# A change to a kernel

A Trainium2 kernel in raw Bass. Each change is traced through the code before it is run; then its result is given, and at the end why.

## The inputs

The reference program's inputs, by name, type and shape:

~~~text
x: float32 [4, 512, 256]
ctx_2048: float32 [4, 1024, 512]
mask_S_fk1: float32 [512]
mask_S_fk0: float32 [512]
L0_xattn_Wq: float32 [256, 1024]
L0_xattn_Wk: float32 [512, 1024]
L0_xattn_Wv: float32 [512, 1024]
L0_xattn_Wo: float32 [1024, 256]
L0_xattn_bo: float32 [256]
L0_xattn_token_indices_A: int32 [2]
L0_xattn_token_indices_B: int32 [2]
L1_xattn_wq: float32 [256, 256]
L1_xattn_wk: float32 [512, 64]
L1_xattn_wv: float32 [512, 64]
L1_xattn_wo: float32 [256, 256]
L1_xattn_norm_w: float32 [256]
L2_xattn_Wq: float32 [256, 1024]
L2_xattn_Wk: float32 [512, 1024]
L2_xattn_Wv: float32 [512, 1024]
L2_xattn_Wo: float32 [1024, 256]
L2_xattn_bo: float32 [256]
L2_xattn_token_indices_A: int32 [2]
L2_xattn_token_indices_B: int32 [2]
L3_xattn_Wq: float32 [256, 1024]
L3_xattn_Wk: float32 [512, 1024]
L3_xattn_Wv: float32 [512, 1024]
L3_xattn_Wo: float32 [1024, 256]
L3_xattn_bo: float32 [256]
L3_xattn_token_indices_A: int32 [2]
L3_xattn_token_indices_B: int32 [2]
~~~

## The kernel

This version passes the check below. Parts that the changes do not touch are left out, as marked.

~~~python
from contextlib import ExitStack
import concourse.bass as bass
from concourse import mybir
ALU = mybir.AluOpType
ACT = mybir.ActivationFunctionType
F32 = mybir.dt.float32
F16 = mybir.dt.float16
I32 = mybir.dt.int32
AX_X = mybir.AxisListType.X
P = 128
B, TQ, C = 4, 512, 256
TK, CT = 1024, 512
CQ, CK, KT, QT = C // P, CT // P, TK // P, TQ // P
LAYERS, PAIRS, HD, GD = 4, 8, 64, 16
STARTS = (0, PAIRS * B, (PAIRS + 4) * B, (2 * PAIRS + 4) * B)
N = (3 * PAIRS + 4) * B
GROUPED = 1
G0, G1 = STARTS[1], STARTS[2]
# ... lines 19 to 21 left out
HALF = 512
RING = 6
STAGES = 4
SUPPRESS = 20.0
EPS = 1e-5
WS = 64.0
VS = 16.0
QS = HD ** -0.5 / WS
GQS = GD ** -0.5 / WS
WQ0, WK0, WV0 = 0, CQ * P, (CQ + CK) * P
GK0 = 2 * CQ * P
WCOLS = WV0 + CK * P
# ... lines 34 to 40 stand in the diff
def grouped(p):
    return G0 <= p < G1
def set_of(p):
    return p // B
def layer_of_set(w):
# ... lines 46 to 48 left out
def wides(p):
    return min(p, G0) + max(p - G1, 0)
def groups(p):
    return min(max(p - G0, 0), G1 - G0)
def units(p):
    return KT * wides(p) + 2 * KT * groups(p)
def queries(p):
    return wides(p) + 2 * groups(p)
def values_before(p):
    return 2 * wides(p) + 2 * min(groups(p), B)
# ... lines 59 to 66 left out
def owner(n):
    p = max(q for q in range(n // KT + 1) if units(q) <= n)
    return p, n - units(p)
# ... lines 70 to 77 left out
def block_bias(s, i):
    first = STARTS[3] - 2
# ... lines 80 to 82 left out
def early(p):
    return p < N and not any(grouped(q) for q in (p - 2, p - 1, p)) and p >= 1
def passes(s):
    places = [[] for _ in range(8)]
    p = s + 1
    if 0 <= p < N:
        for i, u in enumerate(range(1 if early(p) else 0, 8)):
            places[i].append((p, u))
    if early(s + 2):
        places[7].append((s + 2, 0))
    return places
def turned(s):
    return 0 <= s < N - 1 and not grouped(s) and not G0 - 3 <= s < G0
# ... lines 96 to 101 stand in the diff
            if (p, u) in units_there:
                return s, i, units_there.index((p, u))
def opens(p, u):
    s, i, n = place_of(p, u)
    return turned(s) and i % 2 == 0
def closes(p, u):
    s, i, n = place_of(p, u)
    return turned(s) and i % 2 == 1
def split_sums(p):
    return not grouped(p) and not G0 - 3 <= p < G0
def splits(p):
    return wides(p) - min(max(p - (G0 - 3), 0), 3)
def added(kt):
    return max(kt, 1)
def bank_users():
    users = []
    def then(kind, p, bank=None):
        users.append((kind, p, (1 - users[-1][2] if users else 0) if bank is None else bank))
    for s in range(-2, N):
        now, nxt, far, past = 0 <= s < N, 0 <= s + 1 < N, 0 <= s + 2 < N, 0 <= s - 1 < N
# ... lines 122 to 127 left out
        if turned(s):
            def opening(i, bank):
                for p, u in passes(s)[2 * i]:
                    then("mx", units(p) + u, bank)
# ... lines 132 to 135 left out
            if past:
                then("sum" if grouped(s - 1) else "pvb", s - 1, a)
            opening(1, 1 - a)
            if past:
                then("rb" if grouped(s - 1) else "sum", s - 1, a)
            if far:
                then("q0", s + 2, 1 - a)
                if a:
                    then("k0", s + 2, 1)
                then("k1", s + 2, 0)
            if nxt:
                then("v0", s + 1, 1)
            opening(2, 0)
# ... lines 149 to 160 stand in the diff
                then("bias", 2)
                then("bias", 3)
            if rms_batch(s) is not None:
                then("ms", rms_batch(s), 0)
                then("pvb", s - 1, 1)
                then("k0", s + 2, 1)
            else:
                if past:
                    then("sum" if grouped(s - 1) else "pvb", s - 1)
                if s == -1:
                    then("v0", s + 1)
                elif far:
# ... lines 173 to 254 left out
def reaches(eng, sem, value):
    if value > 0:
        eng.wait_ge(sem, value)
def build(nc, a, out):
    with ExitStack() as ctx:
        def sb(name, shape, dt):
            return ctx.enter_context(nc.sbuf_tensor(name, shape, dt))
        def sem(name):
            return ctx.enter_context(nc.semaphore(name))
# ... lines 264 to 281 left out
        v32 = sb("v32", [P, 2, KT, P], F32)
        pt = sb("pt", [P, RING, 2 * TQ], F32)
# ... lines 284 to 286 left out
        o_h = sb("o_h", [P, TQ], F16)
        o_l = sb("o_l", [P, TQ], F16)
        nmx = sb("nmx", [P, 2, QT, 2], F32)
        nm_w = sb("nm_w", [P, QT, 2, HD], F16)
        nmg = sb("nmg", [P, 2, QT, GH], F32)
        q_part = sb("q_part", [P, TQ], F16)
# ... lines 293 to 295 left out
        sq = sb("sq", [P, CQ, TQ], F32)
        v_rms = sb("v_rms", [P, TQ], F32)
        y_rms = sb("y_rms", [P, TQ], F32)
        iota = sb("iota_sb", [P, TK], F16)
        ident = sb("ident_sb", [P, P], F16)
# ... lines 301 to 307 stand in the diff
        stage = [place.rearrange("p a n -> p (a n)").rearrange("p (c k) -> p c k", c=CK)
                 for place in (pt[:, 0:2, :], pt[:, 2:4, :], pt[:, 4:6, :], acc[:])]
        tok_i = y_rms[:, 0:12].bitcast(I32).rearrange("p (w t) -> p w t", w=3)
        tok_w = v_rms[:, 0:12].rearrange("p (w t) -> p w t", w=3)
# ... lines 312 to 318 left out
        own_t = y_rms[:].bitcast(F16)
        other_t = v_rms[:].bitcast(F16)
        halves = sq[:].rearrange("p c t -> p (c t)").bitcast(F16)
        acc_h, acc_l = halves[:, 0:2 * TQ], halves[:, 2 * TQ:4 * TQ]
        ps_st = ctx.enter_context(nc.psum_tensor("ps_st", [P, 2, 2, TQ], F32))
        ps_sm = ctx.enter_context(nc.psum_tensor("ps_sm", [P, 2, HALF], F32))
# ... lines 325 to 328 left out
        s_ctx_in = [sem(f"s_ctx_in{i}") for i in range(STAGES)]
        s_ctx_h = sem("s_ctx_h")
        s_ctx_l = [sem(f"s_ctx_l{b}") for b in range(B)]
# ... lines 332 to 354 left out
        s_v = sem("s_v")
        s_v_sb = sem("s_v_sb")
# ... lines 357 to 363 left out
        s_exp = sem("s_exp")
        s_acc = sem("s_acc")
        s_pva = sem("s_pva")
        s_pva_sb = sem("s_pva_sb")
        s_pvb = sem("s_pvb")
# ... lines 369 to 389 left out
        s_pv = sem("s_pv")
        s_g_o = sem("s_g_o")
        s_ones = sem("s_ones")
        s_wv_in = sem("s_wv_in")
        s_wv_h = sem("s_wv_h")
# ... lines 395 to 400 stand in the diff
        s_end_sum = sem("s_end_sum")
        s_end_rinv = sem("s_end_rinv")
        s_end_o = sem("s_end_o")
        s_end_o_h = sem("s_end_o_h")
        s_end_o_l0 = sem("s_end_o_l0")
        s_end_o_l1 = sem("s_end_o_l1")
        end_pv, end_sum = ps_sm[:, 0], ps_sm[:, 1]
        end_out = ps_st[:, 0]
        order = bank_users()
        place = {(kind, p): bank for kind, p, bank in order}
        def bank(kind, p):
            return ps_j[:, place[kind, p], :]
        def values_of(p):
            b = batch_of(p)
# ... lines 415 to 420 stand in the diff
        def bias_in(n):
            return bank("bias", n) if n < 16 else ps_sm[:, 1]
        def heads_in(p, u):
            if not grouped(p) and p != G1 and opens(p, u):
                return ps_sm[:, 0], bank("mx", units(p) + u)
            if not grouped(p) and p != G1 and closes(p, u):
                return ps_sm[:, 1], ps_sm[:, 0]
            src = maxima_in(p, u)
            return src[:, 0], src[:, 1]
# ... lines 430 to 441 left out
        def _(sp):
            def load_ctx(n):
                b, half = n // 2, n % 2
                if n >= STAGES:
                    sp.wait_ge(s_ctx_l[(n - STAGES) // 2], n % 2 + 1)
                sp.dma_start(stage[n % STAGES], a["ctx_t"].rearrange("b (c p) k -> b p c k", p=P)
                             [b, :, :, half * HALF:(half + 1) * HALF]).then_inc(s_ctx_in[n % STAGES], 16)
            def load_w(w, first=0, last=3):
                layer, q = layer_of_set(w), w - STARTS[layer_of_set(w)] // B
                reaches(sp, s_w_l, w)
                if layer == GROUPED:
                    parts = ((WQ0, "wq", CQ, 2 * P),) + (((GK0, "wk", CK, P),) if q == 0 else ())
                else:
                    parts = ((WK0, "wk", CK, P), (WQ0, "wq", CQ, P), (WV0, "wv", CK, P))
# ... lines 456 to 464 left out
            def build_keys(p):
                g, b = groups(p) // B, batch_of(p)
                sp.wait_ge(s_k_l, values_before(G0 + b) + 2)
# ... lines 468 to 492 left out
            for dst, name in ((ident[:], "ident"), (bo[:], "bo"), (sel[:], "sel"), (unit[:], "unit")):
                sp.dma_start(dst, a[name]).then_inc(s_const, 16)
# ... lines 495 to 519 left out
            for b in range(B - 1):
                sp.wait_ge(s_x, 2 * (N - B + b) + 2)
                sp.dma_start(of_batch(x_out, b), of_batch(x32, b)).then_inc(s_done, 16)
            for c in range(CQ):
                sp.wait_ge(s_x, 2 * (N - 1) + c + 1)
# ... lines 525 to 527 left out
        def _(pool):
            G = nc.gpsimd
            def split_x_hi(layer, b):
# ... lines 531 to 536 left out
                G.tensor_scalar(of_batch(xh, b), of_batch(x32, b), 1.0, None, ALU.mult).then_inc(s_xs_h, 1)
            def split_x_lo(layer, b):
                pool.wait_ge(s_xs_h, B * WIDE.index(layer) + b + 1)
                G.tensor_tensor(of_batch(xl, b), of_batch(x32, b), of_batch(xh, b), ALU.subtract).then_inc(s_xs, 1)
# ... lines 541 to 549 left out
            def context_lo(n):
                pool.wait_ge(s_ctx_h, n + 1)
                keys = slice(n % 2 * HALF, (n % 2 + 1) * HALF)
                G.tensor_tensor(ctx_l[:, n // 2, :, keys], stage[n % STAGES], ctx_h[:, n // 2, :, keys],
                                ALU.subtract).then_inc(s_ctx_l[n // 2], 1)
            def normed_lo(b):
                pool.wait_ge(s_xn_h, b + 1)
                pool.wait_ge(s_q, queries(G0 - B + b + 1))
                G.tensor_tensor(of_batch(xl, b), sq[:], of_batch(xh, b), ALU.subtract).then_inc(s_xs, 1)
            def add(p, kt):
                n = units(p) + kt
                total = acc[:, p % 2, :]
                pool.wait_ge(s_exp, n + 1)
                if kt == 1:
                    if p == 1:
                        pool.wait_ge(s_ctx_l[3], 2)
# ... lines 566 to 576 stand in the diff
            def column_of_ones(p, half):
                pool.wait_ge(s_v_sb, values_before(p) + 1 + half)
                v = values_of(p)[:, half * 4:half * 4 + 4, :].rearrange("p k (g c) -> p k g c", c=GV)
                G.memset(v[:, :, :, GD:GD + 1], 1.0).then_inc(s_ones, 1)
            def normalize(p):
                if grouped(p):
                    pool.wait_ge(s_sum_sb, p + 1)
                else:
                    pool.wait_ge(s_rinv, 2 * wides(p) + 2)
                if grouped(p):
                    pool.wait_ge(s_g_o, groups(p) + 1)
                else:
                    pool.wait_ge(s_o_un, wides(p) + 1)
                o = o_un[:, p % 2, :]
                G.tensor_tensor(o, o, rinv[:], ALU.mult).then_inc(s_o, 1)
            def output_lo(p):
                pool.wait_ge(s_o_h, p + 1)
                reaches(pool, s_out, 2 * p)
                G.tensor_tensor(o_l[:], o_un[:, p % 2, :], o_h[:], ALU.subtract).then_inc(s_o_l, 1)
            def last_slot():
                q = N - 2
                sums_lo(q)
                for kt in range(1, 4):
                    n, total = units(N - 1) + kt, acc[:, (N - 1) % 2, :]
                    pool.wait_ge(s_exp, n + 1)
                    if kt == 1:
                        pool.wait_ge(s_sum, N - 2)
                        first = pt[:, (n - 1) % RING, :]
                    else:
                        pool.wait_ge(s_end_add_g, kt - 1)
                        first = total
                    G.tensor_tensor(total, first, pt[:, n % RING, :], ALU.add).then_inc(s_end_add_g, 1)
                normalize(q)
                output_lo(q)
                first = slice(0, TQ // 2)
# ... lines 612 to 614 left out
            for s in range(-2, N - 1):
                now, far, past = 0 <= s < N, 0 <= s + 2 < N, 0 <= s - 1
# ... lines 617 to 625 left out
                splitting = s >= 0 and far and layer_of(s + 2) != GROUPED and s + 2 - STARTS[layer_of(s + 2)] < B
# ... lines 627 to 632 left out
                if summing:
                    add(s, 1)
                    add(s, 2)
                if turned(s):
                    add(s, 3)
                if s == G0 + 1:
                    normed_lo(rms_batch(s))
# ... lines 640 to 645 stand in the diff
                    add(s, 4)
                if rms_batch(s) is not None and s <= G0:
                    normed_lo(rms_batch(s))
                if summing:
                    add(s, 5)
                    if s - STARTS[layer_of(s)] < B:
                        add_bo(layer_of(s), batch_of(s))
                    add(s, 6)
                    add(s, 7)
# ... lines 655 to 659 left out
        def _(pe):
            MM = nc.tensor.matmul
            filled = [0]
            def take(kind, p):
# ... lines 664 to 667 left out
                if earlier:
                    before, m, _ = earlier[-1]
                    if before == "pvb":
                        pe.wait_ge(s_o_un, wides(m) + 1)
                    elif before == "pv":
                        pe.wait_ge(s_g_o, groups(m) + 1)
                    elif before == "sum" and grouped(m):
                        pe.wait_ge(s_r_q, groups(m) + 1)
                    elif before in ("sum", "rb"):
                        pe.wait_ge(s_sum_sb, m + 1)
                    elif before == "ms" and m < 2:
                        pe.wait_ge(s_xn, m + 1)
                    elif before == "ms":
# ... lines 681 to 686 stand in the diff
                        pe.wait_ge(s_pva_sb, wides(m) + 1)
                    elif before in ("out0", "out1"):
                        pe.wait_ge(s_x, 2 * m + 1 + int(before[3]))
                    elif before in ("nm0", "nm1"):
                        if grouped(m):
                            pe.wait_ge(s_tile, 2 * groups(m) + 1 + int(before[2]))
                        else:
                            pe.wait_ge(s_ext_q, wides(m) + 1)
                    elif before == "bias":
                        pe.wait_ge(s_bias_sb, m + 1)
                    elif before == "mx":
                        pe.wait_ge(s_max, m + 1)
                    else:
                        pe.wait_ge(s_q_l, queries(m) + 1 + int(before[1]))
# ... lines 701 to 707 left out
            def project_k(p, half, part=None):
                b, r, w = batch_of(p), set_of(p) % 2, GK0 if grouped(p) else WK0
                keys = slice(half * HALF, (half + 1) * HALF)
                if part != 1:
                    pe.wait_ge(s_w_l, set_of(p) + 1)
                    pe.wait_ge(s_ctx_l[b], half + 1)
# ... lines 714 to 721 left out
            def project_q(p, tile):
# ... lines 723 to 725 left out
                dst = take(f"q{tile}", p)
# ... lines 727 to 729 left out
            def project_v(p, half, tiles=range(4)):
# ... lines 731 to 738 left out
                dst = bank(f"v{half}", p)
# ... lines 740 to 744 left out
                if 3 in tiles:
                    last.then_inc(s_v, 1)
            def project_out(p, c):
                pe.wait_ge(s_o_l, p + 1)
                pe.wait_ge(s_wo_l, set_of(p) + 1)
                dst = take(f"out{c}", p)
                cc = slice(c * P, (c + 1) * P)
                products(dst, [(wo_h[:, cc], wo_l[:, cc], o_h[:], o_l[:])]).then_inc(s_out, 1)
            def maxima(p, u):
# ... lines 754 to 758 left out
                else:
                    t, half = piece(u)
                    tile = 0
                    pe.wait_ge(s_k_h, values_before(p) + 1 + half)
                    pe.wait_ge(s_q_h, queries(p) + 1)
                if p == G0 and KT <= u < KT + 2:
                    pe.wait_ge(s_exp, units(G0))
                elif p == G1 + 1 and u == 0:
                    pe.wait_ge(s_exp, units(G1))
# ... lines 768 to 776 left out
                dst = heads_in(p, u)
                for h in range(2):
                    d = slice(h * HD, (h + 1) * HD)
                    if h and halved and closes(p, u) and place_of(p, u)[2] == 0:
                        pe.wait_ge(s_max_a, KT * wides(p) + u)
# ... lines 782 to 784 left out
            def rows_of_maxima(p, tile):
                pe.wait_ge(s_nm16, p + 1)
                dst = take(f"nm{tile}", p)
# ... lines 788 to 792 left out
            def scores(p, i):
                r, layer = p % 3, layer_of(p)
                reaches(pe, s_exp, units(p) + 2 * i)
                if i == 0:
# ... lines 797 to 799 left out
                    pe.wait_ge(s_k_l, values_before(p) + 2)
# ... lines 801 to 807 left out
                pe.wait_ge(s_ext_q, wides(p) + 1)
# ... lines 809 to 816 left out
            def extra_scores(p, i):
                reaches(pe, s_exp, units(p) + 2 * i)
                if i == 0:
                    if p == G1:
                        pe.wait_ge(s_max, units(p + 1))
                    pe.wait_ge(s_ext_q, wides(p) + 1)
# ... lines 823 to 828 left out
            def turned_scores(p, i):
                r = p % 3
                if i == 0:
                    pe.wait_ge(s_q_l, queries(p) + 1)
                    pe.wait_ge(s_k_l, values_before(p) + 2)
# ... lines 834 to 841 left out
            def group_scores(p, j):
# ... lines 843 to 845 left out
                else:
                    pe.wait_ge(s_exp, units(p) + j)
                if j < 2:
                    pe.wait_ge(s_tile, 2 * groups(p) + 1 + tile)
# ... lines 850 to 854 left out
            def group_attend(p, kt):
                pe.wait_ge(s_exp, units(p) + 2 * kt + 2)
# ... lines 857 to 859 left out
                g = groups(p) // B
                for h in range(GH):
                    rows = slice(h * GV, (h + 1) * GV)
                    last = MM(bank("pv", p)[rows, :], values_of(p)[:, kt, g * GV:(g + 1) * GV],
                              pt[:, (units(p) + 2 * kt + h // 2) % RING, h % 2 * TQ:(h % 2 + 1) * TQ],
                              start=kt == 0, stop=kt == KT - 1)
                last.then_inc(s_pv, 1)
            def attend(p, part):
                pe.wait_ge(s_exp, units(p) + 4 * part + 4)
                pe.wait_ge(s_v_sb, values_before(p) + 1 + part)
# ... lines 870 to 875 stand in the diff
                last.then_inc(s_pvb if part else s_pva, 1)
            def sums(p):
                if grouped(p):
                    pe.wait_ge(s_g_o, groups(p) + 1)
                    dst = take("sum", p)
                    for t in range(QT):
                        last = MM(dst[:, t * GH:(t + 1) * GH], o_un[:, p % 2, t * P:(t + 1) * P], sel[:], start=True,
# ... lines 883 to 885 left out
                if split_sums(p):
                    pe.wait_ge(s_acc_l, splits(p) + 1)
                    dst = take("sum", p)
# ... lines 889 to 894 left out
                pe.wait_ge(s_acc, ADDS * (wides(p) + 1))
                dst = take("sum", p)
# ... lines 897 to 900 left out
            def rows_of_reciprocals(p):
                pe.wait_ge(s_r_x, groups(p) + 1)
                dst = take("rb", p)
# ... lines 904 to 906 left out
            def mean_squares(b):
                pe.wait_ge(s_sq, b + 1)
                dst = take("ms", b)
# ... lines 910 to 920 left out
            def wide_slot(s):
                now, nxt, far, past = 0 <= s < N, 0 <= s + 1 < N, 0 <= s + 2 < N, 0 <= s - 1 < N
# ... lines 923 to 986 left out
            def turned_slot(s):
                nxt, far, past = s + 1 < N, s + 2 < N, 0 <= s - 1
                places = iter(passes(s))
                def score_block(i):
                    extra_scores(s, i)
                    opening, n = next(places), block_bias(s, i)
# ... lines 993 to 1015 left out
                if far:
                    project_q(s + 2, 0)
                    if not splits_x(s):
                        project_k(s + 2, 0)
                    project_k(s + 2, 1)
                if nxt:
                    project_v(s + 1, 0)
                score_block(2)
# ... lines 1024 to 1036 stand in the diff
                maxima(s, 9)
                attend(s - 1, 1)
                maxima(s, 10)
                maxima(s, 11)
                project_k(s + 2, 0, 0)
# ... lines 1042 to 1049 left out
            def group_slot(s):
                first, last = s == G0, s == G1 - 1
# ... lines 1052 to 1121 left out
            def last_attend(*tiles):
                p = N - 1
                for kt in tiles:
                    pe.wait_ge(s_exp, units(p) + kt + 1)
                    pe.wait_ge(s_v_sb, values_before(p) + 1 + kt // 4)
# ... lines 1127 to 1129 left out
                    last.then_inc(s_end_pv, 1)
            def last_sums():
                pe.wait_ge(s_end_add_g, 3)
# ... lines 1133 to 1139 left out
            def last_slot():
# ... lines 1141 to 1147 left out
                pe.wait_ge(s_max, units(N))
# ... lines 1149 to 1176 left out
        def _(act):
            A = nc.scalar.activation
# ... lines 1179 to 1183 left out
            def context_hi(n):
                act.wait_ge(s_ctx_in[n % STAGES], 16 * (1 + n // STAGES))
                keys = slice(n % 2 * HALF, (n % 2 + 1) * HALF)
                A(ctx_h[:, n // 2, :, keys], stage[n % STAGES], ACT.Copy).then_inc(s_ctx_h, 1)
            def weights_hi(w):
                r = w % 2
                act.wait_ge(s_w_in, 16 * loads_before(w + 1))
                if w >= 2:
                    act.wait_ge(s_v, values_before(B * (w - 1)))
                    act.wait_ge(s_k, values_before(B * (w - 1)))
                    act.wait_ge(s_q, queries(B * (w - 1)))
                    if w == G1 // B + 1:
                        act.wait_ge(s_kb, 16 * builds_before(G1))
# ... lines 1197 to 1204 left out
                else:
                    A(w_h[:, r], w_raw[:], ACT.Copy, scale=WS).then_inc(s_w_h, 1)
            def group_values_hi():
                act.wait_ge(s_wv_in, 16)
                A(wv_h, wv_raw, ACT.Copy, scale=WS).then_inc(s_wv_h, 1)
            def wo_hi(w):
                act.wait_ge(s_wo_in, 16 * (w + 1))
                reaches(act, s_out, 2 * B * w)
                A(wo_h[:], wo_raw[:], ACT.Copy, scale=WS).then_inc(s_wo_h, 1)
            def keys_hi(p, half):
                r, keys = p % 3, slice(half * HALF, (half + 1) * HALF)
                act.wait_ge(s_k, values_before(p) + 1 + half)
                reaches(act, s_st, units(p - 2))
                if grouped(p):
                    A(k_h[:, r, keys], bank(f"k{half}", p), ACT.Copy, scale=flags[:, FLAG_GK:FLAG_GK + 1]
                      ).then_inc(s_k_h, 1)
                else:
                    A(k_h[:, r, keys], bank(f"k{half}", p), ACT.Copy, scale=1 / WS).then_inc(s_k_h, 1)
            def queries_hi(p, tile=0):
                act.wait_ge(s_q, queries(p) + 1 + tile)
                if grouped(p):
                    act.wait_ge(s_q_l, queries(p) + tile)
                    A(q_part[:], bank(f"q{tile}", p), ACT.Copy, scale=flags[:, FLAG_GQ:FLAG_GQ + 1]).then_inc(s_q_h, 1)
                else:
                    reaches(act, s_st, units(p - 2))
                    A(q_h[:, p % 3, :], bank("q0", p), ACT.Copy, scale=QS).then_inc(s_q_h, 1)
            def values(p, half):
                act.wait_ge(s_v, values_before(p) + 1 + half)
                if grouped(p) and batch_of(p) >= 2:
                    act.wait_ge(s_sum, p - 3)
                elif grouped(p):
                    act.wait_ge(s_pvb if half else s_pva, wides(p - 2) + 1)
                elif G1 <= p < G1 + 2:
# ... lines 1238 to 1262 stand in the diff
                if p == G1:
                    act.wait_ge(s_xs, 2 * B)
                A(acc_h, acc[:, p % 2, :], ACT.Copy).then_inc(s_acc_h, 1)
            def sums_out(p):
                if grouped(p):
                    act.wait_ge(s_rb, groups(p) + 1)
                    A(rinv[:], bank("rb", p), ACT.Copy).then_inc(s_sum_sb, 1)
                    return
                act.wait_ge(s_sum, p + 1)
                reaches(act, s_o, p)
                A(rinv[:], bank("sum", p), ACT.Copy).then_inc(s_sum_sb, 1)
            def reciprocals_out(p):
                act.wait_ge(s_r_q, groups(p) + 1)
# ... lines 1276 to 1278 left out
            def first_half_out(p):
                act.wait_ge(s_pva, wides(p) + 1)
                reaches(act, s_o_l, p - 1)
                A(o_un[:, p % 2, :], bank("pva", p), ACT.Copy).then_inc(s_pva_sb, 1)
            def group_out(p):
                act.wait_ge(s_pv, KT * (groups(p) + 1))
                reaches(act, s_o_l, p - 1)
                A(o_un[:, p % 2, :], bank("pv", p), ACT.Copy).then_inc(s_g_o, 1)
            def columns_of_maxima(p):
                reaches(act, s_nm, queries(p))
                if grouped(p):
                    act.wait_ge(s_comb, groups(p) + 1)
                    act.wait_ge(s_st, units(G0))
                    A(nmg_w.rearrange("p t h n -> p (t h) n"),
                      nmg_min.unsqueeze(2).broadcast_to([P, QT * GH, HD]), ACT.Copy).then_inc(s_nm16, 1)
                else:
                    act.wait_ge(s_max, units(p) + KT)
# ... lines 1296 to 1298 left out
            def output_hi(p):
                act.wait_ge(s_o, p + 1)
                reaches(act, s_out, 2 * p)
                A(o_h[:], o_un[:, p % 2, :], ACT.Copy).then_inc(s_o_h, 1)
            def squares(b):
# ... lines 1304 to 1306 left out
                A(sq[:], of_batch(x32, b), ACT.Square, scale=C ** -0.5).then_inc(s_sq, 1)
            def root_mean_squares(b):
                act.wait_ge(s_ms, b + 1)
                reaches(act, s_xn, b)
                if b >= 2:
                    A(v_rms[:], bank("ms", b), ACT.Copy).then_inc(s_ms_sb, 1)
                    act.wait_ge(s_ms_sb, b - 1)
                link(A(y_rms[:], means_of(b), ACT.Ln, bias=flags[:, FLAG_EPS:FLAG_EPS + 1]))
                A(y_rms[:], y_rms[:], ACT.Exp, scale=-0.5).then_inc(s_rsqrt, 1)
            def normed_hi(b):
                act.wait_ge(s_xn, b + 1)
                act.wait_ge(s_q, queries(G0 - B + b + 1))
                A(of_batch(xh, b), sq[:], ACT.Copy).then_inc(s_xn_h, 1)
            def bias_out(n):
                w, (t, half) = n // 8, piece(n % 8)
                act.wait_ge(s_bias, n + 1)
                if WIDE[w] == 2:
                    act.wait_ge(s_v, values_before(G0 + B))
                elif WIDE[w] == 3:
                    act.wait_ge(s_max, units(STARTS[3] - 1) + n % 8 + 1)
                A(bias_m[:, t, half * HALF:(half + 1) * HALF], bias_in(n), ACT.Copy).then_inc(s_bias_sb, 1)
            for dst, name in ((tok_i, "tokens"), (mask_t, "masks"), (flags[:], "flags"), (iota[:], "iota"),
                              (norm_w[:], "norm_w")):
                act.dma_start(dst, a[name]).then_inc(s_early, 16)
            def split_x_hi(b):
                act.wait_ge(s_x_in[b], 16)
                A(of_batch(xh, b), of_batch(x32, b), ACT.Copy).then_inc(s_xs_h, 1)
# ... lines 1334 to 1337 left out
            def wide_slot(s):
                now, nxt, far, past = 0 <= s < N, 0 <= s + 1 < N, 0 <= s + 2 < N, 0 <= s - 1 < N
# ... lines 1340 to 1342 left out
                def bias(*parts):
# ... lines 1344 to 1404 left out
                if nxt and has_values(s + 1):
# ... lines 1406 to 1411 left out
                if s == -2:
                    act.wait_ge(s_early, 16 * N_EARLY)
                    act.wait_ge(s_init, 1)
                    bias(0, 1)
                if now and s % B == 0:
# ... lines 1417 to 1422 stand in the diff
                def exponentials_of(i):
                    if i < 3:
                        block_bias_out(i)
                    exponentials(s, 2 * i)
# ... lines 1427 to 1432 stand in the diff
                if far and splits_x(s):
                    keys_hi(s + 2, 0)
                if grouped(s - 1):
                    reciprocals_out(s - 1)
                exponentials_of(1)
                if past:
# ... lines 1439 to 1449 stand in the diff
                if s % B == 0 and set_of(s) + 1 < N // B:
                    weights_hi(set_of(s) + 1)
                first_half_out(s)
                block_bias_out(3)
# ... lines 1454 to 1459 stand in the diff
                    wo_hi(set_of(s))
            def group_slot(s):
                first, last = s == G0, s == G1 - 1
                if first:
                    keys_hi(s + 2, 0)
# ... lines 1465 to 1467 left out
                for i in range(20 if last else 16):
                    if first:
# ... lines 1470 to 1531 left out
            def last_slot():
# ... lines 1533 to 1544 left out
                for half in range(2):
                    cols = slice(half * (TQ // 2), (half + 1) * (TQ // 2))
                    act.wait_ge(s_end_o, half + 1)
                    A(o_h[:, cols], o_un[:, p % 2, cols], ACT.Copy).then_inc(s_end_o_h, 1)
# ... lines 1549 to 1557 left out
        def _(dve):
            V = nc.vector
# ... lines 1560 to 1564 left out
            def split_lo(dst, src, scale, hi):
                return V.scalar_tensor_tensor(dst, src, scale, hi, ALU.mult, ALU.subtract)
            def flag(i):
                return flags[:, i:i + 1]
            def context_lo(n):
                dve.wait_ge(s_ctx_h, n + 1)
                keys = slice(n % 2 * HALF, (n % 2 + 1) * HALF)
                V.tensor_tensor(ctx_l[:, n // 2, :, keys], stage[n % STAGES], ctx_h[:, n // 2, :, keys],
                                ALU.subtract).then_inc(s_ctx_l[n // 2], 1)
            def weights_lo(w):
# ... lines 1575 to 1584 left out
                else:
                    split_lo(w_l[:, r], w_raw[:], WS, w_h[:, r]).then_inc(s_w_l, 1)
            def group_values_lo():
                dve.wait_ge(s_wv_h, 1)
                split_lo(wv_l, wv_raw, WS, wv_h).then_inc(s_wv_l, 1)
            def wo_lo(w):
                dve.wait_ge(s_wo_h, w + 1)
                split_lo(wo_l[:], wo_raw[:], WS, wo_h[:]).then_inc(s_wo_l, 1)
# ... lines 1593 to 1618 left out
            def keys_lo(p, half):
                r, keys = p % 3, slice(half * HALF, (half + 1) * HALF)
                dve.wait_ge(s_k_h, values_before(p) + 1 + half)
                if G1 <= p < G1 + 3:
                    dve.wait_ge(s_kb, 16 * builds_before(G1))
                to = all_keys(batch_of(p), half) if grouped(p) else k_l[:, r, keys]
                split_lo(to, bank(f"k{half}", p), 1 / WS, k_h[:, r, keys]).then_inc(s_k_l, 1)
            def queries_lo(p, tile=0):
                dve.wait_ge(s_q_h, queries(p) + 1 + tile)
                if grouped(p):
                    dve.wait_ge(s_st, units(p - 2))
                    split_lo(queries_in(p, tile), bank(f"q{tile}", p), GQS, q_part[:]).then_inc(s_q_l, 1)
                else:
                    split_lo(q_l[:, p % 3, :], bank("q0", p), QS, q_h[:, p % 3, :]).then_inc(s_q_l, 1)
# ... lines 1633 to 1653 left out
            def both_halves(p):
                dve.wait_ge(s_max, units(p + 1))
                dve.wait_ge(s_nm16, p)
                V.tensor_reduce(nmg_min, nmg[:].rearrange("p a t h -> p (t h) a"), AX_X, ALU.min
                                ).then_inc(s_comb, 1)
            def group_rows(p, tile):
                dve.wait_ge(s_nm, queries(p) + 1 + tile)
                q = queries_in(p, tile)
                V.scalar_tensor_tensor(q, bank(f"nm{tile}", p), flag(FLAG_GM), q, ALU.mult, ALU.add).then_inc(s_tile, 1)
            def extra_rows(p):
                dve.wait_ge(s_nm, queries(p) + 1)
# ... lines 1665 to 1670 stand in the diff
                o = o_un[:, p % 2, :]
                V.tensor_tensor(o, bank("pvb", p), o, ALU.add).then_inc(s_o_un, 1)
            def reciprocal_by_query(p):
                dve.wait_ge(s_sum, p + 1)
                V.reciprocal(r_q[:], bank("sum", p)[:, 0:QT * GH]).then_inc(s_r_q, 1)
            def reciprocal(p, part):
                dve.wait_ge(s_sum_sb, p + 1)
                r = rinv[:, part * 256:(part + 1) * 256]
                V.reciprocal(r, r).then_inc(s_rinv, 1)
            def add_out(p, c):
                dve.wait_ge(s_out, 2 * p + c + 1)
                reaches(dve, s_x, 2 * (p - B) + c + 1)
                if layer_of(p) in WIDE and p - STARTS[layer_of(p)] < B:
                    dve.wait_ge(s_x_bo, B * WIDE.index(layer_of(p)) + batch_of(p) + 1)
                xs = x32[:, c, batch_of(p) * TQ:(batch_of(p) + 1) * TQ]
                V.scalar_tensor_tensor(xs, bank(f"out{c}", p), 1 / (WS * VS), xs, ALU.mult, ALU.add).then_inc(s_x, 1)
# ... lines 1687 to 1712 left out
            V.tensor_tensor(bias_q[:], mask_t, sq[:, 1, :], ALU.subtract).then_inc(s_init, 1)
            def wide_slot(s):
                now, nxt, far, past = 0 <= s < N, 0 <= s + 1 < N, 0 <= s + 2 < N, 0 <= s - 1 < N
# ... lines 1716 to 1741 left out
                if s < 0:
                    if s == -1:
                        dve.wait_ge(s_ctx_l[1], 1)
# ... lines 1745 to 1760 left out
                if past:
                    add_out(s - 1, 1)
                peak()
                if nxt and not grouped(s + 1):
# ... lines 1765 to 1767 left out
                    queries_lo(s + 2, 1)
            def turned_slot(s):
                nxt, far, past = s + 1 < N, s + 2 < N, 0 <= s - 1
                places = iter(passes(s))
                def peak():
# ... lines 1773 to 1778 stand in the diff
                for w, start in ((1, 8), (2, G1 + 4)):
                    if start <= s < start + 5:
                        token_rows(w, s - start)
                if far and splits_x(s):
# ... lines 1783 to 1790 left out
                    reciprocal(s - 1, 0)
                if far:
                    queries_lo(s + 2)
                    if not splits_x(s):
# ... lines 1795 to 1814 stand in the diff
                    maxima(s, 8)
                    maxima(s, 9)
                    second_half(s - 1)
                    for u in range(10, 15):
# ... lines 1819 to 1823 left out
                for i in range(16):
                    if first:
# ... lines 1826 to 1873 left out
            def last_add(kt):
                p = N - 1
                n, total = units(p) + kt, acc[:, (p - 1) % 2, :]
                dve.wait_ge(s_exp, n + 1)
                if kt == 5:
                    dve.wait_ge(s_sum, p)
                    first = pt[:, (n - 1) % RING, :]
                else:
                    dve.wait_ge(s_end_add, kt - 5)
                    first = total
                V.tensor_tensor(total, first, pt[:, n % RING, :], ALU.add).then_inc(s_end_add, 1)
            def last_slot():
# ... lines 1886 to 1893 left out
                dve.wait_ge(s_end_pv, KT)
                dve.wait_ge(s_o_l, p - 1)
                for half in range(2):
                    cols = slice(half * (TQ // 2), (half + 1) * (TQ // 2))
                    V.reciprocal(rinv[:, cols], end_sum[:, cols]).then_inc(s_end_rinv, 1)
                    dve.wait_ge(s_end_rinv, half + 1)
                    V.tensor_tensor(o_un[:, p % 2, cols], end_pv[:, cols], rinv[:, cols], ALU.mult).then_inc(s_end_o, 1)
                add_out(p - 1, 0)
                dve.wait_ge(s_end_o_h, 2)
                V.tensor_tensor(o_l[:, cols], o_un[:, p % 2, cols], o_h[:, cols], ALU.subtract).then_inc(s_end_o_l1, 1)
                add_out(p - 1, 1)
                for c in range(CQ):
                    dve.wait_ge(s_out, 2 * p + c + 1)
                    xs = x32[:, c, batch_of(p) * TQ:(batch_of(p) + 1) * TQ]
                    V.scalar_tensor_tensor(xs, end_out[:, c], 1 / (WS * VS), xs, ALU.mult, ALU.add).then_inc(s_x, 1)
            for s in range(-2, N - 1):
                if grouped(s):
                    group_slot(s)
                elif turned(s):
                    turned_slot(s)
                else:
                    wide_slot(s)
# ... lines 1916 to 1922 stand in the diff
    flags[:, FLAG_GK] = (rows >= HD) / WS
    flags[:, FLAG_EPS] = EPS
    flags[:, FLAG_GM] = rows % HD == 3 * GD
    sel = (rows[:, None] == np.arange(GH)[None, :] * GV + GD).astype(np.float32)
    tail = np.zeros((GD, TK), np.float16)
    tail[0] = 1.0
    iota = np.tile(np.arange(TK, dtype=np.float16), (P, 1))
    return {"ident": np.eye(P, dtype=np.float16), "flags": flags, "iota": iota, "sel": sel, "tail": tail,
            "unit": np.eye(P, dtype=np.float32)}
def kernel(**inputs):
    import numpy as np
# ... lines 1934 to 1970 left out
~~~

## The check

Each version is built for the chip and then run in the instruction-level simulator with its race detector on. The run must end, and the outputs must be finite and agree with the reference within bounds. A version can fail by a data race, a semaphore race, a deadlock, NaN or inf, wrong values, a read of memory that it has not written, or a refusal by the build. The simulator fills memory that was never written with NaN and refuses most reads of bytes that still belong to an earlier tile.

## Change 1, to the kernel above

~~~diff
--- before.py
+++ after.py
@@ -34,7 +34,9 @@
 BIG = 3.0e38
 NONE = 4096
 N_CONST, N_EARLY = 4, 5
-FLAG_LO, FLAG_M, FLAG_GQ, FLAG_GK, FLAG_EPS, FLAG_GM = range(6)
+FLAG_LO, FLAG_M, FLAG_GQ, FLAG_GK, FLAG_EPS, FLAG_GM, FLAG_PS = range(7)
+PS = 1024.0
+TERM_TILES = (2, 3, 6, 7)
 ADDS = KT - 1
 def layer_of(p):
     return max(n for n in range(LAYERS) if p >= STARTS[n])
@@ -96,6 +98,12 @@
 def splits_x(s):
     p = s + 2
     return p < N and not grouped(p) and p - STARTS[layer_of(p)] < B
+def in_terms(p):
+    return p >= 1 and turned(p - 1) and turned(p) and turned(p + 1)
+def terms_before(p):
+    return sum(in_terms(i) for i in range(p))
+def parted(p, kt):
+    return in_terms(p) and kt in TERM_TILES
 def place_of(p, u):
     for s in (p - 2, p - 1):
         for i, units_there in enumerate(passes(s)):
@@ -149,12 +157,12 @@
             if past:
                 then("out0", s - 1, 1)
             then("pva", s, 0)
-            opening(3, 1)
-            if nxt:
-                then("v1", s + 1, 0)
-                then("nm0", s + 1, 1)
             if past:
                 then("out1", s - 1, 1)
+            opening(3, 0)
+            if nxt:
+                then("v1", s + 1, 1)
+                then("nm0", s + 1, 0)
             continue
         if not grouped(s):
             if s == -1:
@@ -301,7 +309,7 @@
         ones = sb("ones_sb", [P, P], F32)
         ones_h = sb("ones_h_sb", [P, HD], F16)
         bias_q = sb("bias_q", [P, TQ], F16)
-        flags = sb("flags_sb", [P, 6], F32)
+        flags = sb("flags_sb", [P, 7], F32)
         tok_f = sb("tok_f", [P, 3, 4], F32)
         bo = sb("bo_sb", [P, 3 * CQ], F32)
         norm_w = sb("norm_w_sb", [P, CQ], F32)
@@ -395,6 +403,10 @@
         s_wv_l = sem("s_wv_l")
         s_tok = sem("s_tok")
         s_done = sem("s_done")
+        s_v_l = sem("s_v_l")
+        s_p_h = sem("s_p_h")
+        s_p_l_dve = sem("s_p_l_dve")
+        s_p_l_pool = sem("s_p_l_pool")
         s_end_add_g = sem("s_end_add_g")
         s_end_add = sem("s_end_add")
         s_end_pv = sem("s_end_pv")
@@ -415,6 +427,14 @@
             if grouped(p) and b >= 2:
                 return acc[:, b - 2, :].rearrange("p (k d) -> p k d", d=P)
             return v32[:, b if grouped(p) else p % 2]
+        def whole(p, kt):
+            return pt[:, (units(p) + kt + (2 if parted(p, kt) else 0)) % RING, :]
+        def parts(p, kt):
+            both = pt[:, (units(p) + kt) % RING, :].bitcast(F16)
+            return both[:, 0:2 * TQ], both[:, 2 * TQ:4 * TQ]
+        def value_parts(p, half):
+            both = v32[:, p % 2, half * 4 + 2:half * 4 + 4, :].bitcast(F16)
+            return both[:, :, 0:P], both[:, :, P:2 * P]
         def maxima_in(p, u):
             late = G0 < p <= G1 or p == G0 and u >= KT
             return ps_st[:, u % 2] if late else ps_sm[:]
@@ -566,11 +586,15 @@
                     reaches(pool, s_sum, p - 1)
                     if G1 <= p < G1 + 2:
                         pool.wait_ge(s_pv, KT * (groups(p) + p - G1 - 1))
-                    first = pt[:, (n - 1) % RING, :]
+                    first = whole(p, 0)
                 else:
                     pool.wait_ge(s_acc, ADDS * wides(p) + kt - 1)
                     first = total
-                G.tensor_tensor(total, first, pt[:, n % RING, :], ALU.add).then_inc(s_acc, 1)
+                G.tensor_tensor(total, first, whole(p, kt), ALU.add).then_inc(s_acc, 1)
+            def probs_lo(p):
+                pool.wait_ge(s_p_h, 4 * terms_before(p) + 2)
+                hi, lo = parts(p, 3)
+                G.tensor_tensor(lo, whole(p, 3), hi, ALU.subtract).then_inc(s_p_l_pool, 1)
             def sums_lo(p):
                 pool.wait_ge(s_acc_h, splits(p) + 1)
                 G.tensor_tensor(acc_l, acc[:, p % 2, :], acc_h, ALU.subtract).then_inc(s_acc_l, 1)
@@ -640,6 +664,8 @@
                 if past:
                     normalize(s - 1)
                     output_lo(s - 1)
+                if in_terms(s):
+                    probs_lo(s)
                 if summing and not turned(s):
                     add(s, 3)
                 if summing:
@@ -681,6 +707,8 @@
                         pe.wait_ge(s_ms_sb, m - 1)
                     elif before in ("v0", "v1"):
                         pe.wait_ge(s_v_sb, values_before(m) + 1 + int(before[1]))
+                        if in_terms(m):
+                            pe.wait_ge(s_v_l, 2 * terms_before(m) + 1 + int(before[1]))
                     elif before in ("k0", "k1"):
                         pe.wait_ge(s_k_l, values_before(m) + 1 + int(before[1]))
                     elif before == "pva":
@@ -870,6 +898,20 @@
                 dst = take("pvb" if part else "pva", p)
                 for k in range(4):
                     kt = part * 4 + k
+                    if parted(p, kt):
+                        n = terms_before(p)
+                        if k == 2:
+                            pe.wait_ge(s_v_l, 2 * n + 1 + part)
+                        if kt == 3:
+                            pe.wait_ge(s_p_l_pool, n + 1)
+                        else:
+                            pe.wait_ge(s_p_l_dve, 3 * n + {2: 1, 6: 2, 7: 3}[kt])
+                        (vh, vl), (ph, pl) = value_parts(p, part), parts(p, kt)
+                        for i, (v, q) in enumerate(((vh, ph), (vh, pl), (vl, ph))):
+                            for h in range(2):
+                                last = MM(dst[h * HD:(h + 1) * HD, :], v[:, k - 2, h * HD:(h + 1) * HD],
+                                          q[:, h * TQ:(h + 1) * TQ], start=False, stop=k == 3 and i == 2)
+                        continue
                     for h in range(2):
                         last = MM(dst[h * HD:(h + 1) * HD, :], values_of(p)[:, kt, h * HD:(h + 1) * HD],
                                   pt[:, (units(p) + kt) % RING, h * TQ:(h + 1) * TQ], start=k == 0, stop=k == 3)
@@ -1024,13 +1066,13 @@
                 if past:
                     project_out(s - 1, 0)
                 attend(s, 0)
+                if past:
+                    project_out(s - 1, 1)
                 score_block(3)
                 if nxt:
                     project_v(s + 1, 1, range(0, 2))
                     rows_of_maxima(s + 1, 0)
                     project_v(s + 1, 1, range(2, 4))
-                if past:
-                    project_out(s - 1, 1)
             def first_group_slot():
                 s = G0
                 maxima(s, 8)
@@ -1238,25 +1280,59 @@
                     act.wait_ge(s_pv, KT * (groups(p - B) + 1))
                 else:
                     reaches(act, s_pvb if half else s_pva, wides(p - 2) + 1 if p >= 2 else 0)
+                if in_terms(p):
+                    A(values_of(p)[:, half * 4:half * 4 + 2, :],
+                      bank(f"v{half}", p)[:, 0:2 * P].rearrange("p (k d) -> p k d", k=2), ACT.Copy, scale=VS / WS
+                      ).then_inc(s_v_sb, 1)
+                    return
                 A(values_of(p)[:, half * 4:half * 4 + 4, :], bank(f"v{half}", p).rearrange("p (k d) -> p k d", k=4),
                   ACT.Copy, scale=VS / WS).then_inc(s_v_sb, 1)
+            def values_hi(p, half):
+                act.wait_ge(s_v, values_before(p) + 1 + half)
+                if G1 <= p < G1 + 2:
+                    act.wait_ge(s_pv, KT * (groups(p - B) + 1))
+                else:
+                    reaches(act, s_pvb if half else s_pva, wides(p - 2) + 1 if p >= 2 else 0)
+                A(value_parts(p, half)[0], bank(f"v{half}", p)[:, 2 * P:4 * P].rearrange("p (k d) -> p k d", k=2), ACT.Copy,
+                  scale=VS / WS)
+            def place_free(n, lent=True):
+                if n < RING:
+                    act.wait_ge(s_ctx_l[(STAGES + n // 2) // 2], (STAGES + n // 2) % 2 + 1)
+                    return
+                q, k = owner(n - RING)
+                if q == N - 1:
+                    act.wait_ge(s_end_pv, k + 1)
+                    act.wait_ge(s_end_add_g, added(k))
+                elif grouped(q):
+                    act.wait_ge(s_pv, KT * groups(q) + k // 2 + 1)
+                else:
+                    act.wait_ge(s_pvb if k >= 4 else s_pva, wides(q) + 1)
+                    if not parted(q, k):
+                        act.wait_ge(s_acc, ADDS * wides(q) + added(k))
+                q, k = owner(n - 2)
+                if lent and not grouped(q) and parted(q, k):
+                    act.wait_ge(s_acc, ADDS * wides(q) + added(k))
+                    if k == 3:
+                        act.wait_ge(s_p_l_pool, terms_before(q) + 1)
+                    else:
+                        act.wait_ge(s_p_l_dve, 3 * terms_before(q) + {2: 1, 6: 2, 7: 3}[k])
             def exponentials(p, j):
                 n = units(p) + j
                 act.wait_ge(s_st, n + 1)
-                if n >= RING:
-                    q, k = owner(n - RING)
-                    if q == N - 1:
-                        act.wait_ge(s_end_pv, k + 1)
-                        act.wait_ge(s_end_add_g, added(k))
-                    elif grouped(q):
-                        act.wait_ge(s_pv, KT * groups(q) + k // 2 + 1)
-                    else:
-                        act.wait_ge(s_pvb if k >= 4 else s_pva, wides(q) + 1)
-                        act.wait_ge(s_acc, ADDS * wides(q) + added(k))
-                else:
-                    act.wait_ge(s_ctx_l[(STAGES + n // 2) // 2], (STAGES + n // 2) % 2 + 1)
-                src = ps_sm[:] if grouped(p) else ps_st[:, j % 2]
-                A(pt[:, n % RING, :], src.rearrange("p h q -> p (h q)"), ACT.Exp).then_inc(s_exp, 1)
+                if grouped(p):
+                    place_free(n)
+                    A(pt[:, n % RING, :], ps_sm[:].rearrange("p h q -> p (h q)"), ACT.Exp).then_inc(s_exp, 1)
+                    return
+                if parted(p, j):
+                    place_free(n + 2, False)
+                else:
+                    place_free(n)
+                A(whole(p, j), ps_st[:, j % 2].rearrange("p h q -> p (h q)"), ACT.Exp,
+                  bias=flags[:, FLAG_PS:FLAG_PS + 1]).then_inc(s_exp, 1)
+            def probs_hi(p, j):
+                act.wait_ge(s_exp, units(p) + j + 1)
+                place_free(units(p) + j)
+                A(parts(p, j)[0], whole(p, j), ACT.Copy).then_inc(s_p_h, 1)
             def sums_hi(p):
                 act.wait_ge(s_acc, ADDS * (wides(p) + 1))
                 reaches(act, s_sum, p)
@@ -1417,6 +1493,7 @@
                     wo_hi(set_of(s))
             def turned_slot(s):
                 nxt, far, past = s + 1 < N, s + 2 < N, 0 <= s - 1
+                termed = in_terms(s)
                 def block_bias_out(i):
                     if block_bias(s, i) is not None:
                         bias_out(block_bias(s, i))
@@ -1427,6 +1504,8 @@
                     exponentials(s, 2 * i + 1)
                 if grouped(s - 1):
                     group_out(s - 1)
+                if s > 0 and in_terms(s - 1):
+                    probs_hi(s - 1, 7)
                 exponentials_of(0)
                 if past and split_sums(s - 1):
                     sums_hi(s - 1)
@@ -1439,11 +1518,18 @@
                     sums_out(s - 1)
                 if far:
                     queries_hi(s + 2)
-                    if not splits_x(s):
-                        keys_hi(s + 2, 0)
+                if termed:
+                    probs_hi(s, 2)
+                if far and not splits_x(s):
+                    keys_hi(s + 2, 0)
+                if termed:
+                    probs_hi(s, 3)
+                if far:
                     keys_hi(s + 2, 1)
                 if past:
                     output_hi(s - 1)
+                if nxt and in_terms(s + 1):
+                    values_hi(s + 1, 0)
                 if nxt:
                     values(s + 1, 0)
                 exponentials_of(2)
@@ -1454,6 +1540,10 @@
                 if nxt:
                     columns_of_maxima(s + 1)
                 exponentials_of(3)
+                if nxt and in_terms(s + 1):
+                    values_hi(s + 1, 1)
+                if termed:
+                    probs_hi(s, 6)
                 if nxt:
                     values(s + 1, 1)
                 if s % B == 0:
@@ -1665,6 +1755,15 @@
                 reaches(dve, s_st, units(p - 1))
                 V.scalar_tensor_tensor(ext_q[:, p % 2, :], bank("nm0", p), flag(FLAG_M), bias_q[:], ALU.mult, ALU.add
                                        ).then_inc(s_ext_q, 1)
+            def values_lo(p, half):
+                dve.wait_ge(s_v_sb, values_before(p) + 1 + half)
+                hi, lo = value_parts(p, half)
+                split_lo(lo, bank(f"v{half}", p)[:, 2 * P:4 * P].rearrange("p (k d) -> p k d", k=2), VS / WS, hi
+                         ).then_inc(s_v_l, 1)
+            def probs_lo(p, j):
+                dve.wait_ge(s_p_h, 4 * terms_before(p) + {2: 1, 6: 3, 7: 4}[j])
+                hi, lo = parts(p, j)
+                V.tensor_tensor(lo, whole(p, j), hi, ALU.subtract).then_inc(s_p_l_dve, 1)
             def second_half(p):
                 dve.wait_ge(s_pvb, wides(p) + 1)
                 dve.wait_ge(s_pva_sb, wides(p) + 1)
@@ -1773,6 +1872,8 @@
                     for p, u in next(places):
                         maxima(p, u)
                 peak()
+                if s > 0 and in_terms(s - 1):
+                    probs_lo(s - 1, 7)
                 peak()
                 if past and (s - 1) % B == 0:
                     wo_lo(set_of(s - 1))
@@ -1795,20 +1896,28 @@
                         keys_lo(s + 2, 0)
                 if past and not grouped(s - 1):
                     reciprocal(s - 1, 1)
+                if in_terms(s):
+                    probs_lo(s, 2)
                 if far:
                     keys_lo(s + 2, 1)
                 peak()
+                if nxt and in_terms(s + 1):
+                    values_lo(s + 1, 0)
                 peak()
                 if past:
                     add_out(s - 1, 0)
                 if s % B == 0 and set_of(s) + 1 < N // B:
                     weights_lo(set_of(s) + 1)
+                if past:
+                    add_out(s - 1, 1)
                 peak()
                 peak()
                 if nxt:
                     extra_rows(s + 1)
-                if past:
-                    add_out(s - 1, 1)
+                if in_terms(s):
+                    probs_lo(s, 6)
+                if nxt and in_terms(s + 1):
+                    values_lo(s + 1, 1)
             def group_slot(s):
                 first, last = s == G0, s == G1 - 1
                 if first:
@@ -1916,7 +2025,8 @@
             last_slot()
 def constants(np):
     rows = np.arange(P)
-    flags = np.zeros((P, 6), np.float32)
+    flags = np.zeros((P, 7), np.float32)
+    flags[:, FLAG_PS] = np.log(PS)
     flags[:, FLAG_LO] = np.isin(rows % 32, (1, 3))
     flags[:, FLAG_M] = rows % 32 == 4
     flags[:, FLAG_GQ] = GQS * (rows % HD // GD == 2)
~~~

### Trace

1. The hunks in order.
- Constants: `FLAG_PS`, `PS`, `TERM_TILES`; helpers `in_terms`, `terms_before`, `parted`.
- `bank_users`: in turned slots, out1 (bank 1) moves before opening 3, which goes to bank 0; v1 goes to bank 1 and nm0 to bank 0.
- `flags` gets a seventh column. Four semaphores are added: `s_v_l`, `s_p_h`, `s_p_l_dve`, `s_p_l_pool`.
- Views: `whole` (the ring place, two further on for parted tiles), `parts`, `value_parts`.
- Pool: adds read `whole`; `probs_lo` takes tile 3.
- PE: `take` after v0/v1 also waits on `s_v_l`; `attend` uses three fp16 products per parted tile; `project_out(s - 1, 1)` moves up.
- ACT: split value copies, `place_free`, an Exp bias, `probs_hi` at four points.
- DVE: `values_lo`, `probs_lo`, earlier `add_out(s - 1, 1)`. The constants array grows.

2. Range. STARTS = (0, 32, 48, 80), N = 112. Turned slots are 0..28 and 48..110, so `in_terms` holds for 1..27 and 49..109. The slots before and after each such p are turned, so `values_hi(p)` in slot p-1 and `probs_hi(p, 7)` in slot p+1 always have a turned slot to run in. Pair 111 and its special last code use ordinary places.

3. Ring, with u = units(p) and RING = 6. Whole 2 is at u+4, whole 3 at u+5, whole 6 at u+8 (place u+2), whole 7 at u+9 (place u+3). Parts 2, 3, 6, 7 are at u+2, u+3, u+0, u+1. Tiles 0, 1, 4, 5 stay in their own places.

4. Is whole 2 written over live data? `place_free(n + 2, False)` gives owner(u-2) = (p-1, 6): it waits `s_pvb`, which covers parts 6 of p-1. If p-1 is unparted (p = 1 or 49), the `s_acc` wait is added. Whole 6 of p-1 lies at place u, guarded when exponential (p, 0) looks at owner(u-2) and waits for add 6 and `s_p_l_dve` 3t+2. Exponential (p, 1) likewise waits for add 7 and 3t+3. Closed.

5. Is whole 2 lost to exponential (p, 4)? Its lent test is owner(u+2) = (p, 2): it waits add 2 and `s_p_l_dve` 3t+1. Exponential (p, 5) waits add 3 and `s_p_l_pool` t+1. Whole 6 goes over parts 2 after owner(u+2), `s_pva`; attend part 0 had waited for both low halves, so their readers and writers are finished. Closed.

6. Parts. `probs_hi(p, 2)` waits owner(u-4) = (p-1, 4), pvb and add. Tile 3 waits (p-1, 5). Tile 6 waits (p, 0), pva and add 1. Tile 7 waits (p, 1). Each first waits `s_exp`, covering the same-engine read after write. For p = 28 or 110, which follow a parted pair, the same guards hold without parts of their own.

7. Counts. ACT issues highs in the order 2, 3, 6, 7 (7 in the next slot, before that slot's 2), so `s_p_h` is 4t+1..4. DVE waits +1, +3, +4 and Pool +2. DVE lows are 2, 6, 7, matching 3t+1, 2, 3. Each semaphore has one incrementing engine. No ambiguous wait.

8. Can slot start deadlock? ACT does `probs_hi(s - 1, 7)`, then exponential (s, 0), and (s, 1) needs DVE `probs_lo(s - 1, 7)`. DVE reaches that after its first peak, fed by PE opening 0, which the printed order does not tie to exponential (s, 1). PE `attend(s - 1, 1)` needs the same DVE low. Lines 993 to 1015, the rest of the score block, are left out; with place 0 issued beside `extra_scores(s, 0)`, no cycle shows.

9. Middle of the slot. ACT: queries_hi, high 2, keys_hi 0, high 3, keys_hi 1, output_hi, values_hi, values, exponentials 4 and 5. Pool's `output_lo(s - 1)` precedes `probs_lo(s)` and needs output_hi, which does not depend on Pool's low; exponential 5 follows all of them. DVE low 2 needs only high 2. PE's attend(s, 0) comes after score block 2. No cycle.

10. End of the slot. Opening 3 in bank 0 follows pva and waits `s_pva_sb`; `first_half_out(s)` stands before `columns_of_maxima` and exponentials 6, 7 on ACT. Out1 in bank 1 follows out0, whose `add_out(s - 1, 0)` is earlier on DVE. DVE takes `add_out(s - 1, 1)` before the peaks of block 3, matching PE. V1 then waits out1's `s_x`; nm0 waits `s_max`. ACT high 6 needs pva, already met. The orders agree.

11. Banks at the following slot. Lines 132 to 135 hide the first opening. Whatever bank it takes, `take` waits the previous user: nm0 by `s_ext_q`, v1 by `s_v_sb` and `s_v_l`. Both are produced at the end of the previous DVE or ACT slot.

12. Values. `values_hi` has no increment. `values` follows it on ACT and increments `s_v_sb`; the Trainium skill gives ScalarE a strict FIFO queue, so the later increment covers the earlier copy, provided the detector takes engine order the same way. `values_lo` reads the bank only after that, so ACT and DVE do not collide in it. PE waits `s_v_l` before reusing the bank and before k = 2. The overwrite of v32[p % 2] waits pva or pvb of p-2; for p = 49 it waits `s_pv`.

13. Accumulation. Tile k = 0 has start=True for both heads, in different quadrants; terms use start=False on the same columns. The Trainium skill states that such writes accumulate where the bit is set. No second start in that bank × quadrant intervenes.

14. Scale. The Exp bias multiplies every wide tile by 1024, and the sums carry the same factor, so normalization cancels it. Fp16 highs are near 1024, and `acc_h` is at most near 8 × 1024 = 8192, below 65504. Grouped pairs have no factor in either part. The dropped low × low term is about 2^-22 relative.

15. Operands. A 4 KiB place views as 2048 fp16, split 1024 + 1024; two 128-wide fp32 tiles become [P, 2, 256], split at 128. Both matmul operands are fp16, moving width 512. Pool touches SBUF only. SBUF grows by 4 bytes per partition, in `flags`. The bias column is filled in `constants` and loaded before `s_early` is waited.

16. Every printed access closes. The riskiest new one is whole 6/7 in the next pair's places 0/1, closed by the lent test on `owner(n - 2)`. What remains is the un-incremented `values_hi`, the narrowing bitcast of a 3-D slice, and the hidden score-block order. The forecast is a pass.

Verdict before the run: it passes the check (chance of passing: 75 in 100).

### Result

The version passed the check. It also gave the right result on a Trainium2 chip.

## Why change 1 passed

A near version deadlocked:

~~~text
DeadlockException: Deadlock detected!
simulate(): machine quiescent with 7 timeline(s) still parked — deadlock:
  Core 0: ACT waits for PE, PE waits for ACT.
  Core 0: ACT is stuck at I-43080 (Activation, kernel.py:1293): s_pva (Sem149) is 32 and must be >= 33. PE I-18621 (Matmult, kernel.py:916) would add 1, but comes 12 instructions after I-18607, where PE is stuck; 62 more instructions would add to it.
  Core 0: PE is stuck at I-18607 (EventSemaphore, just before kernel.py:734): s_v_sb (Sem139) is 74 and must be >= 75. ACT I-43083 (Activation, kernel.py:1284) would add 1, but comes 2 instructions after I-43080, where ACT is stuck; 125 more instructions would add to it.
[cut]
~~~

From that version to this one:

~~~diff
--- before.py
+++ after.py
@@ -1290,5 +1290,8 @@
             def values_hi(p, half):
                 act.wait_ge(s_v, values_before(p) + 1 + half)
-                reaches(act, s_pvb if half else s_pva, wides(p - 2) + 1 if p >= 2 else 0)
+                if G1 <= p < G1 + 2:
+                    act.wait_ge(s_pv, KT * (groups(p - B) + 1))
+                else:
+                    reaches(act, s_pvb if half else s_pva, wides(p - 2) + 1 if p >= 2 else 0)
                 A(value_parts(p, half)[0], bank(f"v{half}", p)[:, 2 * P:4 * P].rearrange("p (k d) -> p k d", k=2), ACT.Copy,
                   scale=VS / WS)
~~~

The place where it could break most easily is `values_hi(49, 0)`, which ACT runs in slot 48. `in_terms` starts again at pair 49. The buffer is `v32[:, 1]`.

Pair 47 is grouped, so `wides(47) + 1` is 33. `s_pva` stands at 32 until `attend(48, 0)` adds one. The near version waited for that 33. Its message shows ACT stuck at `s_pva` 32 and PE stuck at `s_v_sb` 74, needing 75. Since `values_before(49)` is 74, 75 is the copy of v0 of pair 49, which `values(49, 0)` makes just behind `values_hi`.

In `turned_slot`, `project_v(s + 1, 0)` and `project_out(s - 1, 0)` stand before `attend(s, 0)`. The blocked PE wait is likely the reuse of bank 1 by out0 of pair 47, since `bank_users` puts out0 there after v0. The message does not name the call. The cycle is closed.

The line that keeps it right is `act.wait_ge(s_pv, KT * (groups(p - B) + 1))`. For p = 49 it needs 8 * (13 + 1) = 112, the end of pair 45. That grouped pair is the last reader of `v32[:, 1]`, and its products do not depend on slot 48.

The deciding rule comes from the code: a reuse wait must cover the buffer's real last reader, and what it waits for must be issued before anything that needs the waiter. The result also came out right on a Trainium2 chip.

The trace in hindsight. The forecast was right. Step 12 reached the deciding line with "for p = 49 it waits `s_pv`", but worked out neither the target 112, nor its reader, pair 45, nor the 33 that the general branch would demand. Step 9 lists values_hi with "No cycle" and does not run slot 48, the first slot after the grouped pairs in which it is called. Steps 8 and 11 rest on left-out lines, the rest of the score block and the first opening. Step 12 also left open whether the later increment of `values` covers the un-incremented `values_hi`; the pass settles that for the race detector, and the pass settles the bitcast views for the build.

To carry over. When a copied reuse wait serves a buffer shared by two kinds of pair, evaluate its target at the first pairs after each switch. Check both that it covers the last reader and that what it waits for is issued before anything that needs the waiter.
